# A change to a kernel

A Trainium2 kernel in raw Bass. Each change is traced through the code before it is run; then its result is given, and at the end why.

## The inputs

From the reference program:

~~~python
kernel_name = 'mk_seq_preln_d1_jaxref_r4_5c19c4'
~~~

The reference program's inputs, by name, type and shape:

~~~text
L0_attn_x: float32 [16, 512, 512]
L0_attn_Wq: float32 [256, 512]
L0_attn_Wk: float32 [256, 512]
L0_attn_Wv: float32 [512, 512]
L0_attn_Wog: float32 [512, 512]
L0_attn_Wig: float32 [8, 512]
L0_attn_big: float32 [8]
L0_attn_Wfg: float32 [8, 512]
L0_attn_bfg: float32 [8]
L0_attn_gamma: float32 [8, 64]
L0_attn_Wout: float32 [512, 512]
L0_ffn_w1: float32 [2048, 512]
L0_ffn_b1: float32 [2048]
L0_ffn_w2: float32 [512, 2048]
L0_ffn_b2: float32 [512]
~~~

## The kernel

This version passes the check below. Parts that the changes do not touch are left out, as marked.

~~~python
from contextlib import ExitStack
import concourse.bass as bass
from concourse import mybir
F32 = mybir.dt.float32
F16 = mybir.dt.float16
I32 = mybir.dt.int32
ALU = mybir.AluOpType
ACT = mybir.ActivationFunctionType
AX = mybir.AxisListType
RMAX = bass.bass_isa.ReduceOp.max
RADD = bass.bass_isa.ReduceOp.add
P = 128
CAP = 15.0
MLSTM_EPS = 1e-6
LN_EPS = 1e-5
# ... lines 16 to 22 stand in the diff
class Chain:
    def __init__(self, b, per):
        self.b, self.per, self.n = b, per, 0
    def next(self):
        self.n += 1
        assert self.n <= self.per, self.n
        return at(self.b, self.per, self.n)
DVE_L, DVE_A = 3, 6 + 4 + 4 * 5 + 4 + 2
POOL_A = 4
def block_program(nc, x, Wq, Wk, Wv, Wog, Wig, big, Wfg, bfg, gamma, Wout, w1, b1, w2, b2, out):
    B, S, D = x.shape
    QK, DV_ALL = Wq.shape[0], Wv.shape[0]
    NH, DHV = gamma.shape
    DQ = QK // NH
    FF = w1.shape[0]
    T = S // P
    KD = D // P
    NF = FF // P
    HG = NH * DQ // P
    H4 = NH // HG
    VA = DHV + 1
    GATE_F = 32
    GROWS = GATE_F + NH
    ROW_C, ROW_EM, ROW_G = range(3)
# ... lines 47 to 54 stand in the diff
    U_HT, U_Y, U_X = (14, 15, 16, 20), (17, 21, 24, 25), (18, 19, 22, 23)
    PA_USES = 26
    PS_USES = (1 + NH // 2, NH // 2)
# ... lines 58 to 61 left out
    gate_r = nc.dram_tensor("gate_r", (B, NH, S), F32, kind="Internal").ap()
    gate_w = nc.dram_tensor("gate_w", (B, NH, LATE), F32, kind="Internal").ap()
    with ExitStack() as ctx:
        def sb(name, shape, dt=F32):
            return ctx.enter_context(nc.sbuf_tensor(name, shape, dt))
        def pb(name):
            return ctx.enter_context(nc.psum_tensor(name, [P, 2, 512], F32))
        def sem(name):
            return ctx.enter_context(nc.semaphore(name))
        wT = sb("wT", [P, 2, KD, 4 * D], F16)
        wgT = sb("wgT", [P, 2, KD, GROWS], F16)
        w1T = sb("w1T", [P, KD, FF], F16)
        w2T = sb("w2T", [P, NF, D], F16)
        b1c = sb("b1c", [P, NF])
        b2r = sb("b2r", [P, D])
        gate_bias = sb("gate_bias", [GROWS, 1])
        ident = sb("ident", [P, P])
        ident16 = sb("ident16", [P, P], F16)
        causal = sb("causal", [P, P])
# ... lines 81 to 90 stand in the diff
        thr = sb("thr", [P, 4])
        xin = sb("xin", [P, T, D])
        xres = sb("xres", [P, T, D])
        x1b = sb("x1b", [P, T, D])
# ... lines 95 to 106 left out
        g32 = sb("g32", [P, 2, S])
# ... lines 108 to 116 left out
        th, ge = qT[0:GROWS, 0, :], qT[0:NH, 1, :]
# ... lines 118 to 123 left out
        def qst(b):
            return xres[:, :, :].bitcast(F16).rearrange("p t (a s) -> p (t a) s", s=S) if isinstance(b, int) and b == 0 \
                else gT[:, HI, NF - NH:NF, :]
# ... lines 127 to 140 stand in the diff
        s_wfree = [sem(f"s_wfree{n}") for n in range(4)]
        s_abs = sem("s_abs")
# ... lines 143 to 154 left out
        pa_free = [sem("pa_free0"), sem("pa_free1")]
# ... lines 156 to 184 left out
        def pa_done(b, use):
            return at(b, PA_USES // 2, (KD + use - skipped(b, use)) // 2 + 1)
        def x_use(b, k):
            return (b - 1, U_X[k]) if not (isinstance(b, int) and b == 0) else (-1, k + PA_USES - KD)
        def ps_done(b, n):
            return at(b, PS_USES[n % 2], PS_USES[n % 2] - NH // 2 + n // 2 + 1)
# ... lines 191 to 194 left out
        def tok(t):
            return slice(t * P, (t + 1) * P)
        def per_head(ap, n):
            return ap.rearrange("p (a h) -> p a h", h=H4).unsqueeze(3).to_broadcast([P, HG, H4, n])
        def heads(j):
# ... lines 200 to 208 stand in the diff
            return x2T[:, LO, u % 4, :]
        def pair_bank(q):
            return pf[:, q % 2, :].bitcast(F16).rearrange("p (u k c) -> p u k c", u=2, c=P)
        block = ctx.enter_context(nc.Block())
# ... lines 213 to 234 stand in the diff
                else:
                    sp.wait_ge(pf_fill, at(b - 1, PF_USES, U_T2 + KD))
                sp.dma_start(xres[:, :, :], x[b].rearrange("(t p) d -> p t d", p=P)).then_inc(res_loaded, 16)
            def gate_rows(b):
                sp.wait_ge(r_ok, at(b, 1, 1))
                sp.dma_start(gate_r[b], th[0:NH, :]).then_inc(r_stored, 16)
                sp.wait_ge(gate_act, at(b, 5, 4))
                sp.dma_start(gate_w[b], ge[:, 0:LATE]).then_inc(w_stored, 16)
                if not (isinstance(b, int) and b == 0):
                    sp.wait_ge(ph_fill, at(b, PH_USES, 0))
                sp.wait_ge(r_stored, at(b, 16, 16))
# ... lines 246 to 249 left out
                sp.wait_ge(w_stored, at(b, 16, 16))
                for h in range(H4):
                    for g in range(HG):
                        sp.dma_start(qw[h * DQ:(h + 1) * DQ, g, :],
                                     gate_w[b, g * H4 + h, :].partition_broadcast(DQ)).then_inc(w_loaded, 16)
            def next_x(b):
                sp.wait_ge(pa_fill, pa_filled(*x_use(b, KD - 1)))
                sp.dma_start(xin[:, :, :], x[b + 1].rearrange("(t p) d -> p t d", p=P)).then_inc(x_loaded, 16)
            def store(fb):
                for t in range(T):
                    use = U_F2 + t
                    sp.wait_ge(pf_free[use % 2], pf_done(fb, use))
                    sp.dma_start(out[fb, tok(t), :], x1b[:, t, :]).then_inc(out_stored[t], 16)
            next_x(0)
            gate_rows(0)
            for n in range(4):
                sp.wait_ge(s_tern, 4 * (n + 1))
                sp.dma_start(rows[:, 4 * n:4 * n + 4, :],
                             w2.rearrange("(n p) (c d) -> p n c d", p=P, d=D)[:, n, :, :]).then_inc(s_w12[1][n], 16)
# ... lines 269 to 278 left out
            for t in range(T):
                sp.wait_ge(out_stored[t], 16 * B)
# ... lines 281 to 293 stand in the diff
            nc.gpsimd.affine_select(out=ident[:, :], in_=ident[:, :], compare_op=ALU.not_equal, fill=1.0,
                                    base=0, pattern=[[-1, P]], channel_multiplier=1)
            nc.gpsimd.affine_select(out=causal[:, :], in_=causal[:, :], compare_op=ALU.is_ge, fill=MASKED,
                                    base=0, pattern=[[1, P]], channel_multiplier=-1)
            nc.gpsimd.affine_select(out=own_head[:, :], in_=own_head[:, :], compare_op=ALU.is_ge, fill=0.0,
                                    base=0, pattern=[[-DQ, H4]], channel_multiplier=1).then_inc(s_pchain, 1)
            pool.wait_ge(s_pchain, 2)
            nc.gpsimd.affine_select(out=own_head[:, :], in_=own_head[:, :], compare_op=ALU.is_ge, fill=0.0,
                                    base=DQ - 1, pattern=[[DQ, H4]], channel_multiplier=-1)
            nc.gpsimd.tensor_copy(ident16[:, :], ident[:, :]).then_inc(s_ident, 1)
            def w_sum(n):
                pool.wait_ge(s_asum, n + 1)
                nc.gpsimd.partition_all_reduce(thr[:, 1:2], thr[:, 0:1], P, RADD).then_inc(s_allsum, 1)
            def layer_norm(b):
                pool.wait_ge(var1, at(b, 1, 1))
                nc.gpsimd.tensor_tensor(rstd1[:, :], ve1[:, :], half[:, 0:T], ALU.pow).then_inc(rstd1_ok, 1)
            def ternary_low():
                for u in range(0, UNITS, 2):
# ... lines 312 to 315 left out
                    nc.gpsimd.tensor_scalar(low(u), rows[:, u, :], thr[:, 3:4], None, ALU.is_le).then_inc(s_low[0], 1)
            def decay(b):
                for n in range(NH // 2):
# ... lines 319 to 321 left out
                    nc.gpsimd.tensor_tensor(rows_of, rows_of,
                                            causal[:, :].unsqueeze(1).to_broadcast([P, 2 * T, P]),
                                            ALU.add).then_inc(masked, 1)
            def weigh_queries(b):
                pool.wait_ge(fcol_ok, at(b, 1, 1))
                pool.wait_ge(pa_free[(U_Q + 1) % 2], pa_done(b, U_Q + 1))
                pool.wait_ge(pa_free[U_Q % 2], pa_done(b, U_Q))
                nc.gpsimd.tensor_tensor(qw[:, :, :], qw[:, :, :], qT[:, :, P:S], ALU.mult).then_inc(qw_ok, 1)
            def head_norm(b, j):
                pool.wait_ge(hvar_ok, at(b, T, j + 1))
                nc.gpsimd.tensor_tensor(hinv[:, :], hvar[:, :], half[:, :], ALU.pow).then_inc(pool_a, 1)
                pool.wait_ge(pool_a, at(b, POOL_A, j + 1))
                hc = by_head(cent[j % 2])
                nc.gpsimd.tensor_tensor(hc, hc, per_head(hinv[:, :], DHV), ALU.mult).then_inc(hn_ok, 1)
            def gated_lo(b, j):
                pool.wait_ge(ho_hi, at(b, T, j + 1))
                nc.gpsimd.tensor_tensor(hoT[:, LO, :, tok(j)], hog[j % 2].rearrange("p (k s) -> p k s", s=P),
                                        hoT[:, HI, :, tok(j)], ALU.subtract).then_inc(ho_lo, 1)
            def residual_bias(b, t):
                use = U_Y[t]
                pool.wait_ge(pa_free[use % 2], pa_done(b, use))
                if not (isinstance(b, int) and b == 0):
                    pool.wait_ge(out_stored[t], at(b, 16, 0))
                nc.gpsimd.tensor_tensor(x1b[:, t, :], xres[:, t, :], b2r[:, :], ALU.add).then_inc(x1b_ok, 1)
            def layer_norm2(b):
# ... lines 347 to 354 stand in the diff
                first = isinstance(b, int) and b == 0
                decay(b)
                if first:
# ... lines 358 to 361 left out
                if first:
# ... lines 363 to 376 left out
            with pool.Fori(1, B - 1) as b:
                sequence(b, True)
# ... lines 379 to 399 stand in the diff
                for n in ns:
                    if n % 2 == 0:
                        act.wait_ge(s_w12[w][n // 2], 16)
                    if w == 0 and n == 0:
                        act.wait_ge(gate_act, 5)
                    else:
                        act.wait_ge(s_abs, UNITS // 2 * w + n)
                    if w == 1 and n == 0:
                        act.wait_ge(s_asum, 1)
                    nc.scalar.activation(g32[:, :, :], rows[:, 2 * n:2 * n + 2, :], ACT.Abs,
                                         accum_out=asum[:, n:n + 1]).then_inc(s_abs, 1)
            def ternary_out(w, pairs):
                for q in pairs:
                    act.wait_ge(s_ufill, UNITS // 2 * w + q + 1)
                    if w == 0:
                        dst = w1T[:, :, 2 * q * P:(2 * q + 2) * P].rearrange("p k (u c) -> p u k c", c=P)
                        src = pair_bank(q)
                    else:
                        dst = w2T[:, 8 * (q % 2):8 * (q % 2) + 8, q // 2 * P:(q // 2 + 1) * P]
                        src = pair_bank(q).rearrange("p u k c -> p (u k) c")
                    nc.scalar.activation(dst, src, ACT.Copy).then_inc(pf_free[q % 2], 1)
            def split_hi(b, ks):
                for k in ks:
                    when, use = x_use(b, k)
                    act.wait_ge(pa_fill, pa_filled(when, use))
# ... lines 425 to 430 stand in the diff
                act.wait_ge(gate_dve, at(b, 4, 1))
                nc.scalar.activation(ge, ge, ACT.Exp).then_inc(gate_act, 1)
# ... lines 433 to 445 stand in the diff
                act.wait_ge(pa_fill, pa_filled(b, use))
                nc.scalar.activation(vaug[:, t, :, 0:DHV], pa[:, use % 2, :].rearrange("p (h v) -> p h v", v=DHV),
                                     ACT.Copy, scale=evac[:, W_V:W_V + 1]).then_inc(pa_free[use % 2], 1)
            def output_gate(b, *ns):
                for n in ns:
                    use = U_O + n
                    act.wait_ge(pa_fill, pa_filled(b, use))
                    nc.scalar.activation(sigT[:, n, :], pa[:, use % 2, :], ACT.Copy,
                                         scale=evac[:, W_O:W_O + 1]).then_inc(pa_free[use % 2], 1)
            def sigmoids(b):
                for n in (U_O + 2, U_O + 3):
                    act.wait_ge(pa_free[n % 2], pa_done(b, n))
                nc.scalar.activation(sigT[:, :, :], sigT[:, :, :], ACT.Sigmoid).then_inc(sig_ok, 1)
            def gate_columns(b):
                act.wait_ge(ph_fill, at(b, PH_USES, U_GT + 1))
                nc.scalar.activation(gtok[:, :, :, :], ph[:, 0, :].rearrange("p (t a h) -> p t a h", t=T, h=32)[:, :, 0:3, 0:NH],
                                     ACT.Copy).then_inc(ph_free, 1)
            def keys(b, *ns):
                for n in ns:
                    use = U_K + n
                    act.wait_ge(pa_fill, pa_filled(b, use))
                    nc.scalar.activation(kT[:, n, :], pa[:, use % 2, :], ACT.Copy,
                                         scale=evac[:, W_QK:W_QK + 1]).then_inc(pa_free[use % 2], 1)
            def queries(b, *ns):
# ... lines 470 to 472 left out
                for n in ns:
                    use = U_Q + n
                    act.wait_ge(pa_fill, pa_filled(b, use))
                    nc.scalar.activation(qT[:, n, :], pa[:, use % 2, :], ACT.Copy,
                                         scale=evac[:, W_GELU:W_GELU + 1]).then_inc(pa_free[use % 2], 1)
# ... lines 478 to 486 left out
            def split2_hi(fb, ks):
                for k in ks:
                    act.wait_ge(pf_fill, at(fb, PF_USES, U_T2 + k + 1))
                    nc.scalar.activation(x2T[:, HI, k, :], pf[:, (U_T2 + k) % 2, :], ACT.Copy,
                                         scale=X_SCALE).then_inc(x2_hi, 1)
            def gelu(fb, f):
# ... lines 493 to 498 left out
                nc.scalar.activation(g32[:, f % 2, :], pf[:, use % 2, :], ACT.Gelu, bias=b1c[:, f:f + 1],
                                     scale=1.0 / X_SCALE).then_inc(pf_free[use % 2], 1)
                act.wait_ge(pf_free[use % 2], pf_done(fb, use))
                nc.scalar.activation(gT[:, HI, f, :], g32[:, f % 2, :], ACT.Copy,
                                     scale=wscale[:, W_GELU:W_GELU + 1]).then_inc(g_hi, 1)
            def squares(b, j):
                act.wait_ge(ph_free, at(b, PH_USES, U_H + j + 1))
                nc.scalar.activation(square, cent[j % 2].rearrange("p (a s) -> p a s", a=2), ACT.Square).then_inc(sq_ok, 1)
            def gated_hi(b, j):
                use = U_HT[j]
                act.wait_ge(pa_free[use % 2], pa_done(b, use))
                nc.scalar.activation(hoT[:, HI, :, tok(j)], hog[j % 2].rearrange("p (k s) -> p k s", s=P),
                                     ACT.Copy).then_inc(ho_hi, 1)
            def sequence(b, fb, ahead):
                gates(b)
                run_f = fb is not None
                if run_f:
                    keys(b, 0, 1)
# ... lines 517 to 532 stand in the diff
                output_gate(b, 1)
                if run_f:
# ... lines 535 to 537 left out
                if run_f:
# ... lines 539 to 541 left out
                if run_f:
# ... lines 543 to 567 left out
                gated_hi(b, 3)
                ternary2(6)
# ... lines 570 to 578 stand in the diff
            sequence(B - 1, B - 2, False)
            split2_hi(B - 1, range(KD))
            act.wait_ge(gs_ok, at(B - 1, NF, 0))
            for f in range(NF):
# ... lines 583 to 646 stand in the diff
                for u in units:
                    by_pool = w == 0 and u % 2 == 0
                    if not by_pool:
                        if u >= 4 or w > 0:
                            dve.wait_ge(s_tern, UNITS * w + u - 3)
                        nc.vector.tensor_scalar(low(u), rows[:, u, :], thr[:, 3:4], None, ALU.is_le).then_inc(s_low[1], 1)
# ... lines 653 to 655 left out
                    nc.vector.scalar_tensor_tensor(tern(u), rows[:, u, :], thr[:, 2:3], low(u), ALU.is_ge,
                                                   ALU.subtract).then_inc(s_tern, 1)
            def mean_var(st, mean, dif, dev, order, ch):
                nc.vector.tensor_tensor(mean[:, :], st[:, :, 1], st[:, :, 4], ALU.add)
                nc.vector.tensor_tensor(dif[:, :], st[:, :, 1], st[:, :, 4], ALU.subtract)
                nc.vector.tensor_tensor(dev[:, :], st[:, :, 2], st[:, :, 5], ALU.add).then_inc(order, 1)
                dve.wait_ge(order, ch.next())
                nc.vector.tensor_scalar(mean[:, :], mean[:, :], 0.5, None, ALU.mult)
                nc.vector.scalar_tensor_tensor(dif[:, :], dif[:, :], 0.25, dif[:, :], ALU.mult, ALU.mult)
                nc.vector.tensor_scalar(dev[:, :], dev[:, :], 1.0 / D, LN_EPS, ALU.mult, ALU.add).then_inc(order, 1)
                dve.wait_ge(order, ch.next())
# ... lines 667 to 680 left out
            def split_lo(b, ks):
                for k in ks:
                    when, use = x_use(b, k)
                    dve.wait_ge(x_hi, at(b, KD, k + 1))
                    nc.vector.scalar_tensor_tensor(xT[:, LO, k, :], pa[:, use % 2, :], X_SCALE, xT[:, HI, k, :],
                                                   ALU.mult, ALU.subtract).then_inc(pa_free[use % 2], 1)
            def gate_decay(b, ch, between):
                dve.wait_ge(pa_free[U_GATE % 2], pa_done(b, U_GATE))
                nc.vector.tensor_scalar(ge, th[GATE_F:GROWS, :], CAP, None, ALU.mult).then_inc(dve_a, 1)
                dve.wait_ge(dve_a, ch.next())
                nc.vector.scalar_tensor_tensor(ge, ge, -1.0, ge, ALU.mult, ALU.min).then_inc(gate_dve, 1)
                nc.vector.tensor_scalar(gi, th[0:NH, :], CAP, None, ALU.mult)
                nc.vector.tensor_scalar(gf, th[GATE_F:GROWS, :], CAP, 0.0, ALU.mult, ALU.min)
                between[0]()
                dve.wait_ge(gate_act, at(b, 5, 1))
                nc.vector.tensor_scalar(gu, ge, 1.0, None, ALU.add).then_inc(gate_dve, 1)
                dve.wait_ge(gate_dve, at(b, 4, 2))
                nc.vector.scalar_tensor_tensor(ge, gu, 1.0, ge, ALU.subtract, ALU.subtract).then_inc(dve_a, 1)
                dve.wait_ge(dve_a, ch.next())
                nc.vector.tensor_tensor(gf, gf, ge, ALU.add).then_inc(dve_a, 1)
                dve.wait_ge(dve_a, ch.next())
                dve.wait_ge(gate_act, at(b, 5, 2))
                nc.vector.tensor_tensor(gf, gf, gl, ALU.subtract).then_inc(dve_a, 1)
                dve.wait_ge(dve_a, ch.next())
                nc.vector.tensor_tensor_scan(gu, gf, gi, 0.0, ALU.add, ALU.max).then_inc(gate_dve, 1)
                for j in range(T):
                    last = nc.vector.tensor_tensor_scan(gl[:, tok(j)], one[0:NH, :].to_broadcast([NH, P]), gf[:, tok(j)], 0.0,
                                                        ALU.mult, ALU.add)
                last.then_inc(dve_a, 1)
                dve.wait_ge(dve_a, ch.next())
                nc.vector.tensor_tensor(th[0:NH, :], gl, gu, ALU.subtract).then_inc(r_ok, 1)
                nc.vector.tensor_tensor(stack[0:NH, :], gi, gl, ALU.subtract).then_inc(dve_a, 1)
                dve.wait_ge(dve_a, ch.next())
                dve.wait_ge(r_ok, at(b, 1, 1))
                chunks = (NH, T - 1, P)
                nc.vector.tensor_tensor(ge[:, 0:LATE].rearrange("h (c s) -> h c s", s=P),
                                        th[0:NH, P:S].rearrange("h (c s) -> h c s", s=P),
                                        gu[:, P - 1:LATE:P].unsqueeze(2).to_broadcast(list(chunks)), ALU.add)
                nc.vector.tensor_tensor(gf[:, 0:LATE].rearrange("h (c s) -> h c s", s=P),
                                        stack[0:NH, 0:LATE].rearrange("h (c s) -> h c s", s=P),
                                        th[0:NH, P - 1:LATE:P].unsqueeze(2).to_broadcast(list(chunks)),
                                        ALU.add).then_inc(gate_dve, 1)
                between[1]()
# ... lines 724 to 812 left out
            def residual(b, t, ch):
# ... lines 814 to 821 left out
                dve.wait_ge(dve_a, ch.next())
                if t == T - 1:
                    mean_var(st2, mean2, dif2, dev2, dve_a, ch)
                    nc.vector.tensor_tensor(ve2[:, :], dif2[:, :], dev2[:, :], ALU.add).then_inc(var2, 1)
            def norm2_apply(fb, tiles):
                dve.wait_ge(rstd2_ok, at(fb, 1, 1))
                for t in tiles:
                    dve.wait_ge(x1b_ok, at(fb, T, t + 1))
                    nc.vector.tensor_scalar(xres[:, t, :], xres[:, t, :], mean2[:, t:t + 1], rstd2[:, t:t + 1],
                                            ALU.subtract, ALU.mult).then_inc(xn2_ok, 1)
            def split2_lo(fb, ks):
                for k in ks:
                    use = U_T2 + k
                    dve.wait_ge(x2_hi, at(fb, KD, k + 1))
                    nc.vector.scalar_tensor_tensor(x2T[:, LO, k, :], pf[:, use % 2, :], X_SCALE, x2T[:, HI, k, :],
                                                   ALU.mult, ALU.subtract).then_inc(pf_free[use % 2], 1)
            def gelu_lo(fb, f):
                dve.wait_ge(g_hi, at(fb, NF, f + 1))
                nc.vector.scalar_tensor_tensor(gT[:, LO, f, :], g32[:, f % 2, :], wscale[:, W_GELU:W_GELU + 1],
                                               gT[:, HI, f, :], ALU.mult, ALU.subtract).then_inc(gs_ok, 1)
            def result(fb, t):
# ... lines 843 to 845 left out
                nc.vector.scalar_tensor_tensor(x1b[:, t, :], pf[:, use % 2, :], winv[:, W_GELU:W_GELU + 1], x1b[:, t, :],
                                               ALU.mult, ALU.add).then_inc(pf_free[use % 2], 1)
# ... lines 848 to 858 stand in the diff
                    if h == 1:
                        keys_first(b)
                        chunk_decay(b)
                dve.wait_ge(k_ok, at(b, H4, H4))
                split_parts(b, ca, U_Q, qT[:, :, :])
                for h in range(H4):
                    if run_f and h % 2 == 0:
                        split2_lo(fb, (h, h + 1))
                    stack_heads(qst(b), (HI, LO, HI, LO), h, kq_ok)
# ... lines 868 to 910 left out
                if ahead:
                    split_lo(b + 1, (0, 1))
                gated(b, 3)
                ternary2(12, 13)
                residual(b, 1, ca)
                if ahead:
                    split_lo(b + 1, (2, 3))
                ternary2(14, 15)
                residual(b, 2, ca)
                done(3)
                residual(b, 3, ca)
# ... lines 922 to 934 stand in the diff
            sequence(B - 1, B - 2, False)
            norm2_apply(B - 1, range(T))
# ... lines 937 to 940 left out
                result(B - 1, t)
# ... lines 942 to 966 stand in the diff
                    pe.wait_ge(s_tern, 2 * n + 2)
# ... lines 968 to 973 left out
            def take_pa(b, use):
                count = pa_taken(b, use)
                if not (isinstance(count, int) and count == 0):
                    pe.wait_ge(pa_free[use % 2], count)
# ... lines 978 to 1015 left out
            def gate_columns(b):
                take_ph(b, U_GT)
                pe.wait_ge(gate_act, at(b, 5, 5))
                for t in range(T):
                    last = nc.tensor.transpose(ph[:, 0, t * P:t * P + STACK], stack[:, tok(t)],
                                               ident[0:STACK, 0:STACK])
                last.then_inc(ph_fill, 1)
# ... lines 1023 to 1101 left out
            def down(fb, t, fs):
                bank = take_pf(fb, U_F2 + t) if fs[0] == 0 else pf[:, (U_F2 + t) % 2, :]
                for f in fs:
                    if t == 0 and (f % 4 == 0 or f >= NF - 4):
                        pe.wait_ge(gs_ok, at(fb, NF, max(f + 1, min(f + 4, NF - 4))))
                    for part in (HI, LO):
                        last = nc.tensor.matmul(bank, gT[:, part, f, tok(t)], w2T[:, f, :],
                                                start=(f == 0 and part == HI), stop=(f == NF - 1 and part == LO))
# ... lines 1110 to 1113 left out
            def sequence(b, fb, ahead):
                def hidden(*fs):
                    if fb is not None:
                        for f in fs:
                            up(fb, f)
# ... lines 1119 to 1132 stand in the diff
                    if fb is not None and n in (1, 2):
                        transposes2(fb, (2 * n - 2, 2 * n - 1))
# ... lines 1135 to 1138 left out
                for n in range(NH):
                    if n != 1:
                        scores(b, max(n, 1))
                    if fb is None:
# ... lines 1143 to 1181 left out
                    transposes(b + 1, (3,))
                model(3, QUARTER[3])
# ... lines 1184 to 1191 stand in the diff
            sequence(B - 1, B - 2, False)
            transposes2(B - 1, range(KD))
# ... lines 1194 to 1197 left out
_INS = ["x", "Wq", "Wk", "Wv", "Wog", "Wig", "big", "Wfg", "bfg", "gamma", "Wout"]
_FFN = ["w1", "b1", "w2", "b2"]
# ... lines 1200 to 1213 left out
~~~

## The check

Each version is built for the chip and then run in the instruction-level simulator with its race detector on. The run must end, and the outputs must be finite and agree with the reference within bounds. A version can fail by a data race, a semaphore race, a deadlock, NaN or inf, wrong values, a read of memory that it has not written, or a refusal by the build. The simulator fills memory that was never written with NaN and refuses most reads of bytes that still belong to an earlier tile. The race detector takes semaphore waits and drains, with what follows from them, as order. Queue order serves between TensorE's matmuls and transposes, except in the row-tile case below; on another engine it does not order a compute instruction's write after an earlier compute instruction's read, whatever the distance. It also counts as data races, when nothing orders them, two engines on one PSUM bank and 32-partition quadrant, reads included; two matmuls from different row tiles of one tiling mode into one bank and quadrant; and two Pool instructions in which different Q7 cores both read or both write the same 16 partitions, the cores being counted from each operand's start partition. A wait on an engine's compute instruction covers its earlier compute instructions. Most reads of SBUF or PSUM bytes last written under another tensor's name are refused, padding included.

## Change 1, to the kernel above

~~~diff
--- before.py
+++ after.py
@@ -16,7 +16,8 @@
 MASKED = -30000.0
 X_SCALE = 2.0 ** 11
 H_SCALE = 2.0 ** 12
-TOP = 2.0 ** 14
+TOP = 2.0 ** 15
+TINY = 2.0 ** -100
 HI, LO = 0, 1
 def at(b, per, k):
     return b * per + k
@@ -47,8 +48,10 @@
     STACK = 2 * 32 + NH
     UNITS = FF * D // (P * D)
     LATE = S - P
-    C_QK, C_V, C_O, C_OUT = 0, D, 2 * D, 3 * D
-    W_QK, W_V, W_O, W_OUT, W_GATE, W_GELU = range(6)
+    G_V, G_QK, G_O, G_OUT = range(4)
+    C_V, C_QK, C_O, C_OUT = (g * D for g in range(4))
+    W_GATE, W_V, W_QK, W_O, W_OUT, W_GELU, GAMMA = range(7)
+    EARLY, LATER = slice(W_GATE, W_QK), slice(W_QK, GAMMA)
     assert (T, KD, HG, QK, DV_ALL) == (4, 4, 2, 256, D)
     HEADS = [g * H4 + h for h in range(H4) for g in range(HG)]
     U_GATE, U_V, U_K, U_Q, U_O, U_KLAST = 0, 1, 5, 7, 9, 13
@@ -81,10 +84,12 @@
         own_head = sb("own_head", [P, H4])
         one = sb("one", [P, 1])
         half = sb("half", [P, NH])
-        amax = sb("amax", [P, 6])
-        pow2 = sb("pow2", [P, 6])
+        peak = sb("peak", [P, 7])
+        bound = sb("bound", [P, 7])
+        floor2 = sb("floor2", [P, 6])
         wscale = sb("wscale", [P, 6])
         winv = sb("winv", [P, 6])
+        gcol = sb("gcol", [P, KD])
         split_scale = sb("split_scale", [P, 2])
         evac = sb("evac", [P, 6])
         asum = sb("asum", [P, UNITS // 2])
@@ -127,14 +132,17 @@
         rows = gT[:, :, :, :].bitcast(F32).rearrange("p a n s -> p (a n s)").rearrange("p (n s) -> p n s", s=D)
         pa, pf, ps, ph = pb("pa"), pb("pf"), pb("ps"), pb("ph")
         s_wload = [sem(f"s_wload{g}") for g in range(5)]
-        s_small = sem("s_small")
+        s_bias, s_small = sem("s_bias"), sem("s_small")
         s_w12 = [[sem(f"s_w{w}load{n}") for n in range(4)] for w in (1, 2)]
         s_const = sem("s_const")
         s_ident = sem("s_ident")
         s_pchain = sem("s_pchain")
         s_dchain = sem("s_dchain")
-        s_amax = sem("s_amax")
+        s_sums = sem("s_sums")
+        s_peak = sem("s_peak")
         s_allmax = sem("s_allmax")
+        s_bound = sem("s_bound")
+        s_rbound = sem("s_rbound")
         s_scales = sem("s_scales")
         s_whi = sem("s_whi")
         s_wfill = sem("s_wfill")
@@ -200,9 +208,12 @@
             return ph[:, :, 0:H4 * VA].rearrange("p a (h v) -> p a h v", v=VA)[:, :, :, 0:DHV]
         def by_head(ap):
             return ap.rearrange("p (a h v) -> p a h v", a=HG, h=H4)
-        wbank = [pa[:, 0, :], pa[:, 1, :], ps[:, 0, :], ps[:, 1, :]]
-        W_BANKS = 4 * KD + 1
-        W_READ = [(W_BANKS - n + 3) // 4 for n in range(4)]
+        wbank = [ps[:, 0, :], ps[:, 1, :], pf[:, 0, :], pf[:, 1, :]]
+        USES_V, USE_GATE, USES_QK, USES_O, USES_OUT = range(4), 4, range(5, 9), range(9, 13), range(13, 17)
+        def weight_use(n):
+            return (None, None) if n == USE_GATE else divmod(n - (n > USE_GATE), KD)
+        def w_read(n):
+            return n // 4 + 1
         def tern(u):
             return x2T[:, HI, u % 4, :]
         def low(u):
@@ -213,22 +224,23 @@
         @block.sync
         def _(sp):
             sp.dma_start(xin[:, :, :], x[0].rearrange("(t p) d -> p t d", p=P)).then_inc(x_loaded, 16)
-            for g, parts in enumerate(((Wq, Wk), (Wv,), (Wog,), (Wout,))):
+            for g, parts in enumerate(((Wv,), (Wq, Wk), (Wog,), (Wout,))):
                 n = 4 * g
                 for w in parts:
                     k = w.shape[0] // P
                     sp.dma_start(rows[:, n:n + k, :], w.rearrange("(n p) d -> p n d", p=P)).then_inc(s_wload[g], 16)
                     n += k
-                if g == 0:
+                if g == G_V:
                     sp.wait_ge(s_const, 1)
                     sp.dma_start(th[0:NH, :], Wig).then_inc(s_wload[4], 16)
                     sp.dma_start(th[GATE_F:GROWS, :], Wfg).then_inc(s_wload[4], 16)
-                    sp.dma_start(gate_bias[0:NH, :], big.unsqueeze(1)).then_inc(s_small, 16)
-                    sp.dma_start(gate_bias[GATE_F:GROWS, :], bfg.unsqueeze(1)).then_inc(s_small, 16)
-                    sp.dma_start(g32[:, 0, :], gamma.rearrange("h v -> (h v)").partition_broadcast(P)).then_inc(s_small, 16)
-                    sp.dma_start(b2r[:, :], b2.partition_broadcast(P)).then_inc(s_small, 16)
-                    sp.dma_start(b1c[:, :], b1.rearrange("(n p) -> p n", p=P),
-                                 allow_slow_non_contiguous=True).then_inc(s_small, 16)
+                    sp.dma_start(gate_bias[0:NH, :], big.unsqueeze(1)).then_inc(s_bias, 16)
+                    sp.dma_start(gate_bias[GATE_F:GROWS, :], bfg.unsqueeze(1)).then_inc(s_bias, 16)
+            sp.dma_start(gcol[:, :], gamma.rearrange("h v -> (h v)").rearrange("(k p) -> p k", p=P),
+                         allow_slow_non_contiguous=True).then_inc(s_small, 16)
+            sp.dma_start(b1c[:, :], b1.rearrange("(n p) -> p n", p=P),
+                         allow_slow_non_contiguous=True).then_inc(s_small, 16)
+            sp.dma_start(b2r[:, :], b2.partition_broadcast(P)).then_inc(s_small, 16)
             def stage_a(b):
                 if isinstance(b, int) and b == 0:
                     sp.wait_ge(ps_fill, sum(PS_USES))
@@ -281,13 +293,13 @@
         @block.gpsimd
         def _(pool):
             nc.gpsimd.memset(gate_bias[:, :], 0.0)
+            nc.gpsimd.memset(peak[:, :], 0.0)
             nc.gpsimd.memset(th, 0.0).then_inc(s_const, 1)
             nc.gpsimd.memset(ident[:, :], 0.0)
             nc.gpsimd.memset(causal[:, :], 0.0)
             nc.gpsimd.memset(own_head[:, :], 1.0)
             nc.gpsimd.memset(one[:, :], 1.0)
             nc.gpsimd.memset(stack[:, :], 0.0)
-            nc.gpsimd.memset(amax[:, :], 0.0)
             nc.gpsimd.memset(half[:, :], -0.5)
             nc.gpsimd.memset(vaug[:, :, :, DHV:VA], 1.0).then_inc(s_pchain, 1)
             pool.wait_ge(s_pchain, 1)
@@ -347,8 +359,18 @@
                 pool.wait_ge(var2, at(b, 1, 1))
                 nc.gpsimd.tensor_tensor(rstd2[:, :], ve2[:, :], half[:, 0:T], ALU.pow).then_inc(rstd2_ok, 1)
             layer_norm(0)
-            pool.wait_ge(s_amax, 1)
-            nc.gpsimd.partition_all_reduce(pow2[:, :], amax[:, :], P, RMAX).then_inc(s_allmax, 1)
+            def bounds(cols, sums, peaks, step):
+                pool.wait_ge(s_sums, sums)
+                if peaks:
+                    pool.wait_ge(s_peak, peaks)
+                n = cols.stop - cols.start
+                last = cols.stop + (cols == LATER)
+                nc.gpsimd.partition_all_reduce(bound[:, cols.start:last], peak[:, cols.start:last], P,
+                                               RMAX).then_inc(s_allmax, 1)
+                pool.wait_ge(s_bound, step)
+                nc.gpsimd.tensor_tensor(floor2[:, cols], bound[:, cols], half[:, 0:n], ALU.pow).then_inc(s_rbound, 1)
+            bounds(EARLY, 2, 0, 1)
+            bounds(LATER, 3, 1, 2)
             def sequence(b, ahead):
                 if ahead:
                     layer_norm(b + 1)
@@ -379,21 +401,39 @@
             sequence(B - 1, False)
         @block.scalar
         def _(act):
-            def weights_hi():
-                act.wait_ge(s_scales, 1)
-                for n in range(W_BANKS):
-                    g, k = divmod(n, KD)
+            def sum_squares(g):
+                if g == G_V:
+                    act.wait_ge(s_const, 1)
+                elif g is None:
+                    act.wait_ge(s_sums, 1)
+                else:
+                    act.wait_ge(s_sums, 2)
+                if g is None:
+                    act.wait_ge(s_wload[4], 32)
+                    nc.scalar.activation(x1b[0:GROWS, 0, :], th, ACT.Square,
+                                         accum_out=peak[0:GROWS, W_GATE:W_GATE + 1]).then_inc(s_sums, 1)
+                else:
+                    act.wait_ge(s_wload[g], 32 if g == G_QK else 16)
+                    nc.scalar.activation(x1b[:, :, :], rows[:, 4 * g:4 * g + 4, :], ACT.Square,
+                                         accum_out=peak[:, W_V + g:W_V + g + 1]).then_inc(s_sums, 1)
+            def weights_hi(*uses):
+                for n in uses:
+                    g, k = weight_use(n)
                     act.wait_ge(s_wfill, n + 1)
-                    if g < 4:
-                        nc.scalar.activation(wT[:, HI, k, g * D:(g + 1) * D], wbank[n % 4], ACT.Copy,
-                                             scale=wscale[:, g:g + 1]).then_inc(s_whi, 1)
-                    else:
+                    if n in (USES_V[0], USES_QK[0]):
+                        act.wait_ge(s_scales, 1 if n == USES_V[0] else 2)
+                    if g is None:
                         nc.scalar.activation(wgT[:, HI, :, :], wbank[n % 4][:, 0:KD * GROWS].rearrange("p (k r) -> p k r", r=GROWS),
                                              ACT.Copy, scale=wscale[:, W_GATE:W_GATE + 1]).then_inc(s_whi, 1)
-            def load_w1():
-                for n in range(4):
-                    act.wait_ge(s_wfree[n], W_READ[n])
-                for n in range(4):
+                    else:
+                        scale = gcol[:, k:k + 1] if g == G_OUT else wscale[:, W_V + g:W_V + g + 1]
+                        nc.scalar.activation(wT[:, HI, k, g * D:(g + 1) * D], wbank[n % 4], ACT.Copy,
+                                             scale=scale).then_inc(s_whi, 1)
+            def load_w1(*quarters):
+                for n in quarters:
+                    act.wait_ge(s_wfill, (USES_V, USES_QK, USES_O, USES_OUT)[n][-1] + 1)
+                    if n in (G_O, G_OUT):
+                        act.wait_ge(s_peak, 1)
                     act.dma_start(rows[:, 4 * n:4 * n + 4, :],
                                   w1.rearrange("(n p) d -> p n d", p=P)[:, 4 * n:4 * n + 4, :]).then_inc(s_w12[0][n], 16)
             def absolute_sums(w, *ns):
@@ -425,6 +465,9 @@
                     nc.scalar.activation(xT[:, HI, k, :], pa[:, use % 2, :], ACT.Copy,
                                          scale=X_SCALE).then_inc(x_hi, 1)
             def gates(b):
+                def between(*uses):
+                    if isinstance(b, int) and b == 0:
+                        weights_hi(*uses)
                 act.wait_ge(pa_fill, pa_filled(b, U_GATE))
                 nc.scalar.activation(th, pa[0:GROWS, U_GATE % 2, :], ACT.Tanh, bias=gate_bias[:, 0:1],
                                      scale=evac[0:GROWS, W_GATE:W_GATE + 1]).then_inc(pa_free[U_GATE % 2], 1)
@@ -433,13 +476,16 @@
                 value(b, 0)
                 act.wait_ge(gate_dve, at(b, 4, 2))
                 nc.scalar.activation(gl, gu, ACT.Ln).then_inc(gate_act, 1)
+                between(*USES_QK[0:2])
                 value(b, 1)
+                between(USES_QK[2])
                 value(b, 2)
                 act.wait_ge(gate_dve, at(b, 4, 3))
                 nc.scalar.activation(stack[32:32 + NH, :], gu, ACT.Exp, scale=-1.0).then_inc(gate_act, 1)
                 act.wait_ge(gate_dve, at(b, 4, 4))
                 nc.scalar.activation(ge[:, 0:LATE], ge[:, 0:LATE], ACT.Exp).then_inc(gate_act, 1)
                 nc.scalar.activation(stack[64:64 + NH, 0:LATE], gf[:, 0:LATE], ACT.Exp).then_inc(gate_act, 1)
+                between(USES_QK[3])
                 value(b, 3)
             def value(b, t):
                 use = U_V + t
@@ -517,16 +563,21 @@
                     gate_columns(b)
                     queries(b, 0, 1)
                 else:
+                    load_w1(G_V, G_QK)
+                    weights_hi(*USES_O[0:2])
+                    keys(b, 0)
+                    weights_hi(*USES_O[2:4])
+                    keys(b, 1)
+                    load_w1(G_O)
+                    gate_columns(b)
                     absolute_sums(0, 0)
-                    keys(b, 0)
-                    absolute_sums(0, 1, 2)
-                    keys(b, 1)
-                    gate_columns(b)
-                    absolute_sums(0, 3, 4)
+                    weights_hi(*USES_OUT[0:2])
                     queries(b, 0)
-                    absolute_sums(0, 5)
+                    absolute_sums(0, 1)
+                    weights_hi(*USES_OUT[2:4])
+                    load_w1(G_OUT)
                     queries(b, 1)
-                    absolute_sums(0, 6, 7)
+                    absolute_sums(0, *range(2, 8))
                 decay(b, 0)
                 output_gate(b, 0)
                 decay(b, 2)
@@ -570,9 +621,12 @@
                 if ahead:
                     split_hi(b + 1, (2, 3))
                 ternary2(7)
+            sum_squares(G_V)
+            sum_squares(None)
+            sum_squares(G_QK)
             split_hi(0, range(KD))
-            weights_hi()
-            load_w1()
+            weights_hi(*USES_V)
+            weights_hi(USE_GATE)
             sequence(0, None, True)
             with act.Fori(1, B - 1) as b:
                 sequence(b, b - 1, True)
@@ -583,64 +637,70 @@
                 gelu(B - 1, f)
         @block.vector
         def _(dve):
-            def largest(g):
-                dve.wait_ge(s_wload[g], 32 if g == W_QK else 16)
-                if g == W_OUT:
-                    dve.wait_ge(s_small, 80)
-                    wo = rows[:, 4 * g:4 * g + 4, :]
-                    nc.vector.tensor_tensor(wo, wo, g32[:, 0, :].unsqueeze(1).to_broadcast([P, 4, D]),
-                                            ALU.mult).then_inc(s_dchain, 1)
-                    dve.wait_ge(s_dchain, 1)
-                if g == W_QK:
-                    dve.wait_ge(s_ident, 1)
-                nc.vector.tensor_reduce(amax[:, g:g + 1], rows[:, 4 * g:4 * g + 4, :], AX.XY, ALU.max,
-                                        apply_absolute_value=True)
-            def scales():
-                dve.wait_ge(s_wload[4], 32)
-                nc.vector.tensor_reduce(amax[0:GROWS, W_GATE:W_GATE + 1], th, AX.X, ALU.max, apply_absolute_value=True)
-                nc.vector.tensor_scalar(gate_bias[:, :], gate_bias[:, :], 1.0 / CAP, None, ALU.mult)
-                nc.vector.tensor_reduce(amax[:, W_GELU:W_GELU + 1], b1c[:, :], AX.X, ALU.max,
-                                        apply_absolute_value=True).then_inc(s_amax, 1)
-                dve.wait_ge(s_allmax, 1)
-                nc.vector.tensor_scalar(pow2[:, W_GELU:W_GELU + 1], pow2[:, W_GELU:W_GELU + 1], float(D), None,
-                                        ALU.add).then_inc(s_dchain, 1)
-                dve.wait_ge(s_dchain, 2)
-                bits = pow2[:, :].bitcast(I32)
-                nc.vector.tensor_scalar(bits, bits, 0x7F800000, None, ALU.bitwise_and).then_inc(s_dchain, 1)
-                dve.wait_ge(s_dchain, 3)
-                nc.vector.tensor_scalar(pow2[:, :], pow2[:, :], 2.0 ** -100, 1.0 / TOP, ALU.max, ALU.mult).then_inc(s_dchain, 1)
-                dve.wait_ge(s_dchain, 4)
-                nc.vector.reciprocal(wscale[:, :], pow2[:, :])
-                nc.vector.tensor_copy(winv[:, :], pow2[:, :])
-                nc.vector.tensor_scalar(split_scale[:, 1:2], pow2[:, W_QK:W_QK + 1], 2.0 ** 9, pow2[:, W_QK:W_QK + 1],
-                                        ALU.mult, ALU.mult)
-                for g, c in ((W_QK, 1.0 / X_SCALE), (W_V, 1.0 / X_SCALE), (W_O, 1.0 / X_SCALE), (W_OUT, 1.0 / H_SCALE),
-                             (W_GATE, 1.0 / (X_SCALE * CAP))):
-                    nc.vector.tensor_scalar(evac[:, g:g + 1], pow2[:, g:g + 1], c, None, ALU.mult)
-                nc.vector.tensor_scalar(evac[:, W_GELU:W_GELU + 1], pow2[:, W_QK:W_QK + 1], DQ ** -0.5 / X_SCALE, None,
-                                        ALU.mult).then_inc(s_scales, 1)
-                dve.wait_ge(s_scales, 1)
-                nc.vector.tensor_scalar(split_scale[:, 0:1], wscale[:, W_QK:W_QK + 1], 2.0 ** -9, None, ALU.mult)
-                nc.vector.tensor_scalar(split_scale[:, 1:2], split_scale[:, 1:2], 2.0 ** 9, None,
-                                        ALU.mult).then_inc(s_dchain, 1)
-            def weights_lo():
-                for n in range(W_BANKS):
-                    g, k = divmod(n, KD)
+            ch_setup = Chain(0, 99)
+            def setup_step(ins):
+                ins.then_inc(s_dchain, 1)
+                dve.wait_ge(s_dchain, ch_setup.next())
+            def largest():
+                dve.wait_ge(s_ident, 1)
+                for g in (G_O, G_OUT):
+                    dve.wait_ge(s_wload[g], 16)
+                    nc.vector.tensor_reduce(peak[:, W_V + g:W_V + g + 1], rows[:, 4 * g:4 * g + 4, :], AX.XY, ALU.max,
+                                            apply_absolute_value=True)
+                dve.wait_ge(s_small, 48)
+                nc.vector.tensor_reduce(peak[:, GAMMA:GAMMA + 1], gcol[:, :], AX.X, ALU.max, apply_absolute_value=True)
+                nc.vector.tensor_reduce(peak[:, W_GELU:W_GELU + 1], b1c[:, :], AX.X, ALU.max,
+                                        apply_absolute_value=True).then_inc(s_peak, 1)
+            def bounds(cols, step):
+                dve.wait_ge(s_allmax, step)
+                if step == 2:
+                    gelu, wout, gmax = (bound[:, c:c + 1] for c in (W_GELU, W_OUT, GAMMA))
+                    setup_step(nc.vector.tensor_scalar(gelu, gelu, float(D), None, ALU.add))
+                    magnitudes = bound[:, W_O:GAMMA]
+                    setup_step(nc.vector.scalar_tensor_tensor(magnitudes, magnitudes, 1.0, magnitudes, ALU.mult, ALU.mult))
+                    setup_step(nc.vector.tensor_scalar(wout, wout, gmax, gmax, ALU.mult, ALU.mult))
+                nc.vector.tensor_scalar(bound[:, cols], bound[:, cols], TINY, None, ALU.max).then_inc(s_bound, 1)
+            def scales(cols, step):
+                dve.wait_ge(s_rbound, step)
+                bits = floor2[:, cols].bitcast(I32)
+                setup_step(nc.vector.tensor_scalar(bits, bits, 0x7F800000, None, ALU.bitwise_and))
+                setup_step(nc.vector.tensor_scalar(wscale[:, cols], floor2[:, cols], TOP, None, ALU.mult))
+                setup_step(nc.vector.reciprocal(winv[:, cols], wscale[:, cols]))
+                if step == 1:
+                    dve.wait_ge(s_bias, 32)
+                    nc.vector.tensor_scalar(gate_bias[:, :], gate_bias[:, :], 1.0 / CAP, None, ALU.mult)
+                    nc.vector.tensor_scalar(evac[:, W_V:W_V + 1], winv[:, W_V:W_V + 1], 1.0 / X_SCALE, None, ALU.mult)
+                    nc.vector.tensor_scalar(evac[:, W_GATE:W_GATE + 1], winv[:, W_GATE:W_GATE + 1], 1.0 / (X_SCALE * CAP), None,
+                                            ALU.mult).then_inc(s_scales, 1)
+                else:
+                    qk = winv[:, W_QK:W_QK + 1]
+                    nc.vector.tensor_scalar(evac[:, W_QK:W_QK + 1], qk, 1.0 / X_SCALE, None, ALU.mult)
+                    nc.vector.tensor_scalar(evac[:, W_GELU:W_GELU + 1], qk, DQ ** -0.5 / X_SCALE, None, ALU.mult)
+                    nc.vector.tensor_scalar(evac[:, W_O:W_O + 1], winv[:, W_O:W_O + 1], 1.0 / X_SCALE, None, ALU.mult)
+                    nc.vector.tensor_scalar(evac[:, W_OUT:W_OUT + 1], winv[:, W_OUT:W_OUT + 1], 1.0 / H_SCALE, None, ALU.mult)
+                    nc.vector.tensor_scalar(split_scale[:, 0:1], wscale[:, W_QK:W_QK + 1], 2.0 ** -5, None, ALU.mult)
+                    nc.vector.tensor_scalar(split_scale[:, 1:2], qk, 2.0 ** 10, qk, ALU.mult, ALU.mult)
+                    nc.vector.tensor_scalar(gcol[:, :], gcol[:, :], wscale[:, W_OUT:W_OUT + 1], None, ALU.mult).then_inc(s_scales, 1)
+                dve.wait_ge(s_scales, step)
+            def weights_lo(*uses):
+                for n in uses:
+                    g, k = weight_use(n)
                     dve.wait_ge(s_whi, n + 1)
-                    if g < 4:
+                    if g is None:
+                        hi, lo = (wgT[:, part, :, :] for part in (HI, LO))
+                        src = wbank[n % 4][:, 0:KD * GROWS].rearrange("p (k r) -> p k r", r=GROWS)
+                        scale = wscale[:, W_GATE:W_GATE + 1]
+                    else:
                         hi, lo = (wT[:, part, k, g * D:(g + 1) * D] for part in (HI, LO))
                         src = wbank[n % 4]
-                    else:
-                        hi, lo = (wgT[:, part, :, :] for part in (HI, LO))
-                        src = wbank[n % 4][:, 0:KD * GROWS].rearrange("p (k r) -> p k r", r=GROWS)
-                    nc.vector.scalar_tensor_tensor(lo, src, wscale[:, g:g + 1], hi, ALU.mult,
-                                                   ALU.subtract).then_inc(s_wfree[n % 4], 1)
+                        scale = gcol[:, k:k + 1] if g == G_OUT else wscale[:, W_V + g:W_V + g + 1]
+                    nc.vector.scalar_tensor_tensor(lo, src, scale, hi, ALU.mult, ALU.subtract).then_inc(s_wfree[n % 4], 1)
             def threshold(w):
                 dve.wait_ge(s_abs, UNITS // 2 * (w + 1))
                 nc.vector.tensor_reduce(thr[:, 0:1], asum[:, :], AX.X, ALU.add).then_inc(s_asum, 1)
                 dve.wait_ge(s_allsum, w + 1)
                 nc.vector.tensor_scalar(thr[:, 2:3], thr[:, 1:2], 1.0 / (FF * D), 0.7, ALU.mult, ALU.mult).then_inc(s_dchain, 1)
-                dve.wait_ge(s_dchain, 6 + w)
+                dve.wait_ge(s_dchain, ch_setup.next())
                 nc.vector.tensor_scalar(thr[:, 3:4], thr[:, 2:3], -1.0, None, ALU.mult).then_inc(s_thr, 1)
                 dve.wait_ge(s_thr, w + 1)
             def ternary(w, units):
@@ -848,11 +908,15 @@
             def sequence(b, fb, ahead):
                 ca = Chain(b, DVE_A)
                 run_f = fb is not None
-                gate_decay(b, ca, [lambda: norm2_apply(fb, (0, 1)) if run_f else None,
-                                   lambda: norm2_apply(fb, (2, 3)) if run_f else None])
+                gate_decay(b, ca, [lambda: norm2_apply(fb, (0, 1)) if run_f else weights_lo(*USES_QK[0:2]),
+                                   lambda: norm2_apply(fb, (2, 3)) if run_f else weights_lo(*USES_QK[2:4])])
+                if not run_f:
+                    weights_lo(*USES_O)
                 if ahead:
                     norm_stats(b + 1)
                     norm_apply(b + 1)
+                if not run_f:
+                    weights_lo(*USES_OUT)
                 split_parts(b, ca, U_K, kT[:, :, :])
                 for h in range(H4):
                     stack_heads(kst, (HI, HI, LO, LO), h, k_ok)
@@ -922,13 +986,15 @@
                 assert ca.n == DVE_A, ca.n
             norm_stats(0)
             norm_apply(0)
-            largest(W_QK)
-            split_lo(0, range(KD))
-            largest(W_V)
-            largest(W_O)
-            largest(W_OUT)
-            scales()
-            weights_lo()
+            bounds(EARLY, 1)
+            split_lo(0, (0, 1))
+            scales(EARLY, 1)
+            split_lo(0, (2, 3))
+            weights_lo(*USES_V)
+            weights_lo(USE_GATE)
+            largest()
+            bounds(LATER, 2)
+            scales(LATER, 2)
             sequence(0, None, True)
             with dve.Fori(1, B - 1) as b:
                 sequence(b, b - 1, True)
@@ -942,25 +1008,28 @@
         @block.tensor
         def _(pe):
             PARTS = ((HI, HI), (HI, LO), (LO, HI))
-            def weights():
-                pe.wait_ge(s_ident, 1)
-                pe.wait_ge(s_amax, 1)
-                for n in range(2):
-                    pe.wait_ge(pa_free[n], pa_done(*x_use(0, 2 + n)))
-                for n in range(W_BANKS):
-                    g, k = divmod(n, KD)
+            def weights(*uses):
+                for n in uses:
+                    g, k = weight_use(n)
                     bank = wbank[n % 4]
+                    if n == 0:
+                        pe.wait_ge(s_ident, 1)
+                    if g is None:
+                        pe.wait_ge(s_wload[4], 32)
+                    elif k == 0:
+                        pe.wait_ge(s_wload[g], 32 if g == G_QK else 16)
                     if n >= 4:
                         pe.wait_ge(s_wfree[n % 4], n // 4)
                     for i in range(4):
-                        if g < 4:
+                        if g is not None:
                             last = nc.tensor.transpose(bank[:, tok(i)], rows[:, 4 * g + i, tok(k)], ident[:, :])
                         else:
                             last = nc.tensor.transpose(bank[:, i * GROWS:(i + 1) * GROWS], th[:, tok(i)],
                                                        ident[0:GROWS, 0:GROWS])
                     last.then_inc(s_wfill, 1)
-                for n in range(4):
-                    pe.wait_ge(s_wfree[n], W_READ[n])
+            def weights_ready(*uses):
+                for n in uses:
+                    pe.wait_ge(s_wfree[n % 4], w_read(n))
             def ternary_transpose(w, pairs):
                 for q in pairs:
                     n = UNITS // 2 * w + q
@@ -1119,14 +1188,31 @@
                 def model(t, fs):
                     if fb is not None:
                         down(fb, t, fs)
+                first = fb is None
+                def prepare(*uses):
+                    if first:
+                        weights(*uses)
+                if first:
+                    weights_ready(USE_GATE)
                 gates(b)
+                prepare(*USES_QK[0:2])
+                if first:
+                    weights_ready(*USES_V)
                 for t in range(T):
                     tokens(b, U_V + t, xT, t, C_V)
+                    prepare(*USES_QK[t + 2:t + 3])
+                prepare(*USES_O[0:2])
+                if first:
+                    weights_ready(*USES_QK)
                 for n in range(HG):
                     features(b, U_K + n, C_QK + QK + n * P)
+                    prepare(USES_O[n + 2])
                 gate_columns(b)
                 for n in range(HG):
                     features(b, U_Q + n, C_QK + n * P)
+                    prepare(*USES_OUT[2 * n:2 * n + 2])
+                if first:
+                    weights_ready(*USES_O, *USES_OUT)
                 key_tokens_first(b)
                 for n in range(KD):
                     features(b, U_O + n, C_O + n * P)
@@ -1184,8 +1270,9 @@
                 project(b, 2)
                 ternary2(7)
                 project(b, 3)
+            weights(*USES_V)
             transposes(0, range(KD))
-            weights()
+            weights(USE_GATE)
             sequence(0, None, True)
             with pe.Fori(1, B - 1) as b:
                 sequence(b, b - 1, True)
~~~

### Trace

1. Hunks in order.
 - Constants: TOP becomes 2^15, TINY is new. Columns are renumbered: W_GATE=0, W_V=1, W_QK=2, W_O=3, W_OUT=4, W_GELU=5, GAMMA=6. EARLY is 0:2, LATER is 2:6.
 - SBUF: `peak`, `bound`, `floor2`, `gcol` replace `amax`, `pow2`.
 - Semaphores: s_bias, s_sums, s_peak, s_bound, s_rbound are added, s_amax goes.
 - `wbank` moves from pa/ps to ps/pf; weight uses are renumbered 0..16.
 - SP: Wv is loaded first; gamma goes to `gcol`; s_small now counts 48.
 - Pool: the memset of `peak`, then two `bounds` steps.
 - ACT: `sum_squares`; `weights_hi` split into pieces inside `gates` and `sequence`; `load_w1` in quarters.
 - DVE: `largest`, `bounds`, `scales`; `weights_lo` split into pieces, some passed as `between` of `gate_decay`.
 - PE: `weights` split into pieces between the first sequence's matmuls; `weights_ready` waits.

2. Loads and constants. Pool's `memset(peak)` and `memset(gate_bias)` stand before `memset(th, 0.0).then_inc(s_const, 1)`. SP and ACT wait for s_const 1, and a wait covers the earlier Pool instructions. gcol, b1c and b2r give 3×16 = 48, which matches `dve.wait_ge(s_small, 48)`. gate_bias gives 2×16 = 32 on s_bias, which DVE waits for before scaling it. These close.

3. Sums on ACT. Do the three Square outputs collide in x1b? The second waits s_sums 1 and the third s_sums 2, so each follows the previous write. The accumulator columns are peak 1 (V), 0 (gate, 0:GROWS) and 2 (QK). Pool's first reduction reads 0:2 after s_sums 2, while ACT may write column 2: different bytes. Pool's second reads 2:7 after s_sums 3 and s_peak 1. DVE writes columns 3, 4, 6, 5 behind s_ident, which follows Pool's memset. Ordered.

4. Scale arithmetic. For V, QK and gate the bound is already a sum of squares; `magnitudes = bound[:, W_O:GAMMA]` squares columns 3, 4, 5 only, and wout is multiplied twice by gmax. Pool's power -0.5 gives 1/norm, the mask takes it down to a power of two, and ×2^15 keeps every scaled weight at or below 32768, under fp16's limit. split_scale: (2^-5)² × 2^10 = 1, as (2^-9)² × 2^18 = 1 was. gcol[p,k] = gamma[k*128+p], which is the partition of a transposed Wout chunk k. The values hold.

5. Setup handshakes. DVE `bounds(EARLY, 1)` waits s_allmax 1, set by Pool after s_sums 2, which ACT reaches from the loads alone. s_bound 1 then releases Pool's power, and s_rbound 1 releases `scales(EARLY, 1)`. Does split_lo(0,(0,1)), placed between, block? It needs x_hi from ACT's split_hi, which needs PE's transposes; PE's `weights(*USES_V)` uses n=0..3 with no s_wfree wait, so it passes. ACT's V pieces wait s_scales 1, and DVE reaches that after split_lo (0,1). Use 4: PE waits s_wfree[0] 1, DVE's `weights_lo(*USES_V)` gives it. After use 4, s_whi is 5. Then `largest`, `bounds(LATER, 2)`, `scales(LATER, 2)` need s_small, s_allmax 2 and s_rbound 2, all supplied by Pool without `sequence`. Setup completes.

6. PE in the first sequence. `weights_ready(USE_GATE)`: w_read(4) = 2 on s_wfree[0], met by uses 0 and 4. `gates(0)` is issued. `prepare(5, 6)` needs s_wfree[1] and [2] at 1: met by V uses 1 and 2. So s_wfill reaches 7. V tokens follow; nothing here waits directly for use 5's evacuation yet.

7. DVE and ACT in the first sequence. Can the order of `weights_lo(5, 6)` against the gate handshake be satisfied? DVE's gate_decay(0) runs:
 - `ge` from th, then `.then_inc(gate_dve, 1)`: gate_dve = 1;
 - gi, gf;
 - `between[0]()`, which with run_f False is `weights_lo(*USES_QK[0:2])`, n=5 first: `dve.wait_ge(s_whi, n + 1)`, i.e. s_whi ≥ 6;
 - only after it, `dve.wait_ge(gate_act, at(b, 5, 1))` and `tensor_scalar(gu, ge, 1.0, ...).then_inc(gate_dve, 1)`: gate_dve = 2.

 ACT's gates(0) runs:
 - Tanh, the wait gate_dve ≥ 1, Exp to gate_act 1;
 - `value(b, 0)`;
 - `act.wait_ge(gate_dve, at(b, 4, 2))`, i.e. gate_dve ≥ 2;
 - Ln;
 - only then `between(*USES_QK[0:2])`, i.e. weights_hi(5, 6), whose first activation takes s_whi from 5 to 6.

8. Is there another source for either count? s_whi is incremented only in `weights_hi`; its calls before this point are `weights_hi(*USES_V)` and `weights_hi(USE_GATE)`, 4 + 1 = 5. gate_dve has four increments per sequence, matching `at(b, 4, ...)`: the min, gu, the gu scan and the chunk add. In sequence 0 only the first precedes `between[0]()`. Each engine's stream is in program order and a wait holds what follows on that engine, so ACT cannot issue use 5 past its gate_dve wait and DVE cannot issue gu past its s_whi wait. DVE waits for s_whi 6 with 5 in it; ACT waits for gate_dve 2 with 1 in it. The cycle has two members and does not depend on timing.

9. Remaining places.
 - `between[1]` (uses 7, 8): ACT emits use 7 after Ln and value(1), use 8 after its last Exp, which needs gate_dve 4; DVE reaches between[1] after giving 4. That pair is consistent.
 - Bank reuse: w_read(16) = 5 on s_wfree[0] counts 0, 4, 8, 12, 16; w_read(9) = 3 counts 1, 5, 9. PE waits for O and OUT before key_tokens_first.
 - `load_w1` of O and OUT waits s_peak 1, protecting DVE's reads of rows.
 - Threshold's s_dchain counts come from ch_setup.next(), agreeing with the setup increments. The lines of up/scores for the first sequence are left out, but they come later than step 7.

10. Weighing. Steps 2 to 6 show no earlier unordered access or illegal operand in setup. The fault of steps 7 and 8 is met in the first sequence on every schedule: DVE's low half of the first QK chunk is placed before the gate step that ACT needs to reach that chunk's high half. The run is forecast to stop with DVE and ACT waiting on each other, and PE behind them.

Verdict before the run: it deadlocks (chance of passing: 3 in 100).

### Result

The version deadlocked.

~~~text
DeadlockException: Deadlock detected!
simulate(): machine quiescent with 47 timeline(s) still parked — deadlock:
  core 0 I-1465: parked on SemWait { wait: SyncWait { sync_type: semaphore, id: 125, ant_name: Some("s_whi"), wait_mode: sem_ge_imm, wait_value: Some(6), wait_reg: None }, receive_overhead_ns: 7 }
  core 0 I-296: parked on SemWait { wait: SyncWait { sync_type: semaphore, id: 164, ant_name: Some("var1"), wait_mode: sem_ge_imm, wait_value: Some(2), wait_reg: None }, receive_overhead_ns: 35 }
  core 0 I-2971: parked on SemWait { wait: SyncWait { sync_type: semaphore, id: 154, ant_name: Some("pa_free0"), wait_mode: sem_ge_imm, wait_value: Some(4), wait_reg: None }, receive_overhead_ns: 29 }
[cut]
~~~

## Trying a fix

Steps 7 and 8 found it: I-1465 parked at s_whi 6 is use 5 in `weights_lo`. The cut message lacks ACT's wait for gate_dve 2. ACT must supply uses 5 and 6 before that wait; moving `between(*USES_QK[0:2])` does so, leaving `gate_decay` unchanged.

~~~diff
--- before.py
+++ after.py
@@ -475,7 +475,7 @@
                 nc.scalar.activation(ge, ge, ACT.Exp).then_inc(gate_act, 1)
                 value(b, 0)
+                between(*USES_QK[0:2])
                 act.wait_ge(gate_dve, at(b, 4, 2))
                 nc.scalar.activation(gl, gu, ACT.Ln).then_inc(gate_act, 1)
-                between(*USES_QK[0:2])
                 value(b, 1)
                 between(USES_QK[2])
~~~

PE fills uses 5 and 6 from banks already freed by V, and s_scales is 2 after setup. ACT therefore raises s_whi to 7, DVE passes both low halves and gives gate_dve 2. Uses 7 to 16 then form a consistent order on the printed lines. The remaining risk is a race or count in left-out lines that the stop hid, such as a later user of pf or ps; a pass is likely. Chance of passing: 83 in 100.

The patched version passed the check.

The run confirms that the program ends with outputs within bounds in the simulator; the patched version was not run on a chip. The patch cures the cycle and keeps the split. "ACT must supply uses 5 and 6 before that wait" is too strong: DVE's call could instead follow the `gu` increment. Given up is Ln ahead of those two high halves.

## Why change 1 failed

The rule is that engines whose streams are held by waits need at least one order in which each count is raised ahead of the wait for it. It comes from the code's waits. The Trainium skill's architecture page gives each engine its own instruction stream, synchronized by semaphores, so a chip would hang too (not run). Before the change the first sequence's callbacks returned None, and all 17 uses of `wbank` were split in setup.

The trace in hindsight. The forecast was right, and by the real cause; steps 7 and 8 decided it. The result confirms that setup completes, as step 5 said, since DVE had reached the first sequence. The patched version settles step 9's open places for the simulator: `between[1]`, bank reuse and the later uses do not block, and the lines of up/scores that step 9 set aside as left out bring no failure there. One detail of step 5 is false: s_small is raised by SP's three DMAs, not supplied by Pool, which gives only s_allmax 2 and s_rbound 2 of the three it names. Its "from the loads alone" is also false: ACT's `sum_squares(G_V)` waits for s_const 1 from Pool as well. Setup does not need `sequence` for either count, so the conclusion of that step stands.

To carry over. When one engine's work is slotted into a handshake between two engines, check for each slot that whatever its work waits for is produced without a wait, direct or through other engines, for what follows that slot.
